# A change to a kernel

A Trainium2 kernel in raw Bass for eight cores. Each change is traced through the code before it is run; then its result is given, and at the end why.

## The inputs

From the reference program:

~~~python
kernel_name = 'mk_seq_preln_d1_jaxref_2048_a7bc33'
def setup_inputs(seed: int = 0):
    np.random.seed(seed)
    _w = jnp.asarray
    def _L0_attn_setup():
        import jax, jax.numpy as jnp
        import numpy as np
        import math
        B, T, D = (2, 2048, 2048)
        H, G, DQ, DV = (16, 4, 128, 128)
        REP = H // G
        ROPE_THETA = 10000.0
        def _rope(x):
            t = x.shape[2]
            inv_freq = 1.0 / ROPE_THETA ** (jnp.arange(0, DQ, 2, dtype=jnp.float32) / DQ)
            freqs = jnp.arange(t, dtype=jnp.float32)[:, None] * inv_freq[None, :]
            freqs = jnp.repeat(freqs, 2, axis=-1)
            cos, sin = (jnp.cos(freqs), jnp.sin(freqs))
            x2 = x.reshape(*x.shape[:-1], DQ // 2, 2)
            rot = jnp.stack([-x2[..., 1], x2[..., 0]], axis=-1).reshape(x.shape)
            return x * cos + rot * sin
        def _alibi(t):
            slopes = 2.0 ** (-jnp.arange(1, H + 1, dtype=jnp.float32) * 8.0 / H)
            pos = jnp.arange(t, dtype=jnp.float32)
            diff = jnp.abs(pos[:, None] - pos[None, :])
            return -diff[None, :, :] * slopes[:, None, None]
        key = jax.random.key(seed)
        ks = jax.random.split(key, 5)
        s = 0.02
        return {'hidden_states': jax.random.normal(ks[0], (B, T, D), jnp.float32), 'Wq': jax.random.normal(ks[1], (D, H * DQ), jnp.float32) * s, 'Wk': jax.random.normal(ks[2], (D, G * DQ), jnp.float32) * s, 'Wv': jax.random.normal(ks[3], (D, G * DV), jnp.float32) * s, 'Wo': jax.random.normal(ks[4], (H * DV, D), jnp.float32) * s, 'bo': jnp.zeros((D,), jnp.float32)}
    _L0_attn_in = _L0_attn_setup()
    def _L0_ffn_setup():
        import jax, jax.numpy as jnp
        import numpy as np
        GROUP_SIZE = 64
        def ternary_quant(w_fp32, g=GROUP_SIZE):
            w = w_fp32.astype(jnp.bfloat16)
            w_g = w.reshape(-1, g)
            scale = jnp.clip(jnp.mean(jnp.abs(w_g), axis=-1, keepdims=True), 1e-08, None)
            q = jnp.clip(jnp.round(w_g / scale), -1, 1)
            w_hat = (q * scale).reshape(w.shape)
            return w + jax.lax.stop_gradient(w_hat - w)
        def rms_norm(x):
            eps = jnp.finfo(x.dtype).eps.astype(jnp.float32)
            xf = x.astype(jnp.float32)
            inv = jax.lax.rsqrt(jnp.mean(xf * xf, axis=-1, keepdims=True) + eps)
            return (xf * inv).astype(x.dtype)
        key = jax.random.key(seed)
        k1, k2, k3 = jax.random.split(key, 3)
        B, S, D = (2, 2048, 2048)
        H = 4 * D
        x = jax.random.normal(k1, (B, S, D), dtype=jnp.float32).astype(jnp.bfloat16)
        w_gate_up = jax.random.normal(k2, (2 * H, D), dtype=jnp.float32) * 0.02
        w_proj = jax.random.normal(k3, (D, H), dtype=jnp.float32) * 0.02
        return {'x': x, 'w_gate_up': w_gate_up, 'w_proj': w_proj}
    _L0_ffn_in = _L0_ffn_setup()
    _d = {
        "L0_attn_hidden_states": _L0_attn_in["hidden_states"],
        "L0_attn_Wq": _L0_attn_in["Wq"],
        "L0_attn_Wk": _L0_attn_in["Wk"],
        "L0_attn_Wv": _L0_attn_in["Wv"],
        "L0_attn_Wo": _L0_attn_in["Wo"],
        "L0_attn_bo": _L0_attn_in["bo"],
        "L0_ffn_w_gate_up": _L0_ffn_in["w_gate_up"],
        "L0_ffn_w_proj": _L0_ffn_in["w_proj"],
    }
    _x0 = _d["L0_attn_hidden_states"]
    _d["L0_attn_hidden_states"] = jax.random.normal(jax.random.fold_in(jax.random.key(seed), 1), (2, 4096, 2048), dtype=_x0.dtype)
    del _x0
    return _d
~~~

## The kernel

This version passes the check below. Parts that the changes do not touch are left out, as marked.

~~~python
import numpy as np
import ml_dtypes
from contextlib import ExitStack
import concourse.bass as bass
import concourse.mybir as mybir
F32 = mybir.dt.float32
BF16 = mybir.dt.bfloat16
AF = mybir.ActivationFunctionType
ALU = mybir.AluOpType
AX = mybir.AxisListType
BF = ml_dtypes.bfloat16
SOFTCAP = 30.0
ROPE_THETA = 10000.0
LN_EPS = 1e-5
RMS_EPS = float(np.finfo(np.float32).eps)
SCALE_MIN = float(np.float32(BF(1e-8)))
T, D, H, G, HFF = 4096, 2048, 16, 4, 8192
DC = D // 128
NT, NCH = T // 128, T // 512
ORDER = (0, 2, 3, 4, 1, 5, 6, 7)
NSTEP = 144
NSLOT = 8
OWN = 128 * NSLOT
GW = G * 128
REP = H // G
# ... lines 26 to 28 left out
NBLK = NB1 + DC * 4
BASE = 16512
KB = 1024
CS = 1.0 / (SOFTCAP * float(np.sqrt(128.0)))
SLOPES = [float(np.float32(2.0) ** np.float32(-(h + 1) * 8.0 / H)) for h in range(H)]
def tiles_of(lane):
    return [lane + 4 * k for k in range(8)] + [t for t in range(NT) if t % 4 != lane]
def quad(b):
    return (b, 8 + 3 * b, 9 + 3 * b, 10 + 3 * b)
def wo_dc(n):
    return n if n < DC else 2 * DC - 1 - n
def wo_slot(n):
    return n % 6 if n < DC else (wo_slot(2 * DC - 1 - n) if n < DC + 6 else wo_slot(n - 6))
def wo_loaded(n):
    return n < DC or n >= DC + 6
def wo_count(n):
    return sum(1 for k in range(n + 1) if wo_loaded(k) and wo_slot(k) == wo_slot(n))
GROUPS = ([(blk, tc) for tc in range(2) for blk in range(4)]
          + [(blk, tc) for blk in range(4, NB1) for tc in range(2)])
def done(blk):
    if blk < 4:
        return 5 + blk
    return 2 * blk + 2 if blk < NB1 else 2 * NB1 + blk - NB1 + 1
def gate_count(blk, tc):
    return blk + 1 + tc if blk >= 4 else 2 * tc + blk // 2 + 1
def up_count(blk, tc):
    return blk + tc if blk >= 5 else 2 * tc + blk // 2 + 1
def chunk_items(ci, kinds):
    return [(kind, ci, i) for kind in kinds for i in range(4)]
ITEMS = (chunk_items(0, "TKV") + [("Q", 0, h) for h in range(8)] + chunk_items(1, "TKV")
         + [("Q", 0, h) for h in range(8, 16)] + chunk_items(2, "TKV") + chunk_items(3, "TKV")
         + chunk_items(4, "TKV") + [("Q", 4, h) for h in range(16)]
         + chunk_items(5, "TKV") + chunk_items(6, "TKV") + chunk_items(7, "TKV"))
NPRE = 32
SHARE = [4, 8, 8]
for n_items, n_steps in ((12, 8), (40, 28), (12, 20), (12, 24)):
    SHARE += [n_items * (i + 1) // n_steps - n_items * i // n_steps for i in range(n_steps)]
SHARE += [0] * (NSTEP - len(SHARE))
STEPS = [(k, g, b) for k in range(NSLOT) for g in range(G) for b in range(k + 1)]
def place(item):
    return ITEMS.index(item)
def ended(item):
    return sum(1 for it in ITEMS[:place(item) + 1] if it[0] != "T")
def roped(item):
    return sum(1 for it in ITEMS[:place(item)] if it[0] in "KQ")
def valued(item):
    return sum(1 for it in ITEMS[:place(item)] if it[0] == "V")
def queried(item):
    return sum(1 for it in ITEMS[:place(item)] if it[0] == "Q")
def first_bank(item):
    return sum(2 if it[0] == "T" else 1 for it in ITEMS[:place(item)])
BANK_USE = [(it, j) for it in ITEMS for j in range(2 if it[0] == "T" else 1)]
def head_place(i, m):
    return 4 * (i + 1) // (m + 1)
def diagonals(n):
    return sum(1 for k, g, b in STEPS[:n + 1] if k == b)
def x_slot(n):
    return n % 4 if n < 8 else n % 2
def x_count(n):
    return sum(1 for m in range(n + 1) if x_slot(m) == x_slot(n))
def x_before(n):
    return max([m for m in range(n) if x_slot(m) == x_slot(n)], default=-1)
def host_inputs(ins):
    x = np.ascontiguousarray(np.asarray(ins["x"], dtype=np.float32))
    inv = (1.0 / ROPE_THETA ** (np.arange(0, 128, 2, dtype=np.float64) / 128))
    split = np.concatenate([np.arange(0, 128, 2), np.arange(1, 128, 2)])
    wk = np.asarray(ins["Wk"], dtype=np.float32).reshape(DC, 128, G, 128)[:, :, :, split]
    wkt = np.ascontiguousarray(wk.transpose(1, 0, 2, 3)).reshape(128, DC * GW)
    wv = np.asarray(ins["Wv"], dtype=np.float32).reshape(DC, 128, GW)
    wvt = np.ascontiguousarray(wv.transpose(1, 0, 2)).reshape(128, DC * GW)
    wq = np.asarray(ins["Wq"], dtype=np.float32).reshape(DC, 128, H, 128)[:, :, :, split]
    wqt = np.ascontiguousarray(wq.transpose(2, 1, 0, 3)).reshape(H * 128, DC * 128)
    abias = np.zeros((128, H * 8), dtype=np.float32)
    for h in range(H):
        for b in range(8):
            abias[:, h * 8 + b] = np.float32(
                np.float64(CS) * np.float64(SLOPES[h]) * (b * -512.0))
    bo_fm = np.ascontiguousarray(np.asarray(ins["bo"], dtype=np.float32).reshape(128, DC))
    wo = np.asarray(ins["Wo"], dtype=np.float32).reshape(H, 128, 128, DC)
    wot = np.ascontiguousarray(wo.transpose(3, 1, 0, 2)).reshape(DC * 128, H * 128)
    w1 = np.asarray(ins["w_gate_up"], dtype=np.float32).reshape(2, 4, 128, 16, 128, 16)
    w1t = w1.transpose(1, 3, 0, 4, 5, 2).reshape(NB1 * 128, D)
    w2 = np.asarray(ins["w_proj"], dtype=np.float32).reshape(128, DC, 4, 128, 16)
    w2t = w2.transpose(1, 2, 3, 4, 0).reshape(DC * 4 * 128, 2048)
    wt = np.concatenate([w1t, w2t], axis=0)
    p = np.arange(128, dtype=np.int64)
    in_maps = []
    for c in range(8):
        b, lane = c // 4, c % 4
        tiles = np.array(tiles_of(lane))
        order = (tiles[:, None] * 128 + p[None, :]).reshape(-1)
        qall = order[:OWN]
        xs = x[b][order, :]
# ... lines 122 to 124 left out
        near = np.array([tiles[t] - tiles[0] for t in quad(0)])
        dist = (128 * near[None, :, None] + p[:, None, None] - p[None, None, :]).reshape(128, 512)
        in_maps.append(dict(
            x_all=xs, wq=wqt, wk=wkt, wv=wvt,
            wo=wot, bo_fm=bo_fm, wt=wt,
            cos_fm=cos_fm, sin_fm=sin_fm,
            ident=np.eye(128, dtype=BF), ones_sq=np.ones((128, 128), dtype=BF),
            blk4=np.kron(np.eye(32, dtype=np.float32), np.ones((4, 4), dtype=np.float32)).astype(BF),
            x_ofm=np.ascontiguousarray(
                xs[:OWN, :].T.reshape(128, DC, OWN).transpose(1, 0, 2)).reshape(D, OWN),
            abias=abias, dist=dist.astype(np.float32), causal=(dist <= 0).astype(BF),
        ))
    return in_maps
def assemble(results):
    out = np.empty((2, T, D), dtype=np.float32)
    for c in range(8):
        b, lane = c // 4, c % 4
        qall = (np.array(tiles_of(lane)[:NSLOT])[:, None] * 128 + np.arange(128)[None, :]).reshape(-1)
        out[b, qall, :] = results[c]["out_fm"].reshape(DC, 128, OWN).transpose(2, 1, 0).reshape(OWN, D)
    return out
SEMS = ("const wkv atab taba tabb xt0 xt1 xt2 xt3 wq0 wq1 wq2 bns bna half vareps rstd lnout ltp levac proj rope vevac "
        "qk stt tanh expo mask pv cevac dcopy recip ctx "
        "wo0 wo1 wo2 wo3 wo4 wo5 xin0 xin1 xin2 xin3 womm wores x1copy x1sq x1stat s2small s2rs ln2 x1store "
        "raw0 raw1 raw2 raw3 wpart wtot wsc wabs wsgn wmask wmul wq grp gate up sq sqmm "
        "r2small r2ln r2rs x1ld0 x1ld1 oscale oadd out0 out1").split()
class Prog:
    pass
def build():
    nc = bass.Bass("TRN2", target_bir_lowering=False)
    P = Prog()
    P.nc = nc
    top = ExitStack()
    EI, EO = "ExternalInput", "ExternalOutput"
    ap = {}
    for n_, sh, dt_, kd in [
        ("x_all", [T, D], F32, EI),
        ("wq", [H * 128, DC * 128], F32, EI), ("wk", [128, DC * GW], F32, EI),
        ("wv", [128, DC * GW], F32, EI), ("wo", [H * 128, D], F32, EI),
        ("bo_fm", [128, DC], F32, EI),
        ("wt", [NBLK * 128, 2048], F32, EI), ("x_ofm", [D, OWN], F32, EI),
        ("cos_fm", [128, T], F32, EI), ("sin_fm", [128, T], F32, EI),
        ("ident", [128, 128], BF16, EI), ("ones_sq", [128, 128], BF16, EI), ("blk4", [128, 128], BF16, EI),
        ("abias", [128, H * 8], F32, EI), ("dist", [128, 512], F32, EI), ("causal", [128, 512], BF16, EI),
        ("out_fm", [D, OWN], F32, EO),
        ("x1s", [D, OWN], F32, "Internal"),
    ]:
        ap[n_] = nc.dram_tensor(n_, sh, dt_, kind=kd).ap()
    P.ap = ap
    P.s = {s: top.enter_context(nc.semaphore(s)) for s in SEMS}
    P.pq = top.enter_context(nc.psum_tensor("pq4", [128, 2048], F32))
    P.p4 = top.enter_context(nc.psum_tensor("pf4t", [128, 512], F32))
    P.p5 = top.enter_context(nc.psum_tensor("pf5t", [128, 512], F32))
    P.p6 = top.enter_context(nc.psum_tensor("pf6t", [128, 512], F32))
    P.p7 = top.enter_context(nc.psum_tensor("pf7t", [128, 512], F32))
    b = {}
    P.b = b
    def at(off, name, shape, dtype):
        b[name] = nc.alloc_sbuf_tensor_at(name, shape, dtype, offset=BASE + off)
        size = shape[1] * (4 if dtype == F32 else 2)
        end = off + (size + 31) // 32 * 32
        assert BASE + end <= 229344, name
        return end
# ... lines 187 to 263 left out
def pf(P, i, tw=512):
    if i < 4:
        return P.pq[:, i * 512: i * 512 + tw]
    return (P.p4, P.p5, P.p6, P.p7)[i - 4][:, 0:tw]
def own(P, name, dc, tc):
    return P.b[name][:, dc * OWN + tc * 512: dc * OWN + tc * 512 + 512]
def key_tile(P, g, st):
    o = (st // 4) * 2048 + g * 512 + (st % 4) * 128
    return P.b["kfm"][:, o:o + 128]
def value_tile(P, st):
    o = (7 - st // 4) * 2048 + (st % 4) * 512
    return P.b["vtm"][:, o:o + 512]
def q_cols(P, k, g):
    o = k * 2048 + g * 512
    return P.b["qctx"][:, o:o + 512]
def ctx_half(P, hc, tc):
    return P.b["qctx"][:, tc * 8192:(tc + 1) * 8192].rearrange("p (k f) -> p k f", f=2048)[:, :, hc * 128:hc * 128 + 128]
def lnfm(P, ci):
    return P.b["lnfm1" if ci == 1 else "lnfm0"]
def probs(P, n, i):
    return P.b[f"pr{n % 2}"][:].rearrange("p (h k q) -> p h k q", h=4, k=4)[:, :, i, :]
def chunk(P, k, c):
    return P.b[f"aw{k % 4}"][:, c * 128:(c + 1) * 128]
def sum_bank(P, k):
    return pf(P, (6 if k < 4 else 4) + k % 2)
def pe_program(e, P):
    s, b, pq = P.s, P.b, P.pq
    ident, ones = b["ident_sb"], b["ones_sq_sb"]
    e.wait_ge(s["const"], 64)
    def wait_bank(u):
        if u >= 2:
            (kind, ci, i), j = BANK_USE[u - 2]
            if kind == "T":
                e.wait_ge(s["levac"], 2 * (4 * ci + i) + j + 1)
            elif kind == "V":
                e.wait_ge(s["vevac"], valued((kind, ci, i)) + 1)
            else:
                e.wait_ge(s["rope"], 4 * roped((kind, ci, i)) + 3)
    def project(item):
        kind, ci, i = item
        u = first_bank(item)
        ln = lnfm(P, ci)
        if kind == "T":
            n = 4 * ci + i
            e.wait_ge(s["lnout"], n + 1)
            for j in range(2):
                wait_bank(u + j)
                tp = pf(P, 6 + (u + j) % 2).bitcast(BF16)
                for c in range(8):
                    m = e.transpose(tp[:, c * 128:(c + 1) * 128],
                                    b[f"ln1tm{n % 2}"][:, (8 * j + c) * 128:(8 * j + c + 1) * 128], ident[:])
                m.then_inc(s["ltp"], 1)
            return
        bank = pf(P, 6 + u % 2)
        wait_bank(u)
        if kind == "Q":
            n = queried(item)
            e.wait_ge(s[f"wq{n % 3}"], 16 * (n // 3 + 1))
            for dc in range(DC):
                m = e.matmul(bank, b[f"wqh{n % 3}"][:, dc * 128:(dc + 1) * 128], ln[:, dc * 512:(dc + 1) * 512],
                             start=(dc == 0), stop=(dc == DC - 1))
        elif kind == "K":
            if i == 0:
                e.wait_ge(s["levac"], 8 * ci + 8)
                e.wait_ge(s["wkv"], 32)
            for dc in range(DC):
                m = e.matmul(bank, b["wkb"][:, dc * GW + i * 128: dc * GW + i * 128 + 128],
                             ln[:, dc * 512:(dc + 1) * 512], start=(dc == 0), stop=(dc == DC - 1))
        else:
            for dc in range(DC):
                m = e.matmul(bank, ln[:, dc * 512 + i * 128: dc * 512 + i * 128 + 128],
                             b["wvb"][:, dc * GW:(dc + 1) * GW], start=(dc == 0), stop=(dc == DC - 1))
        m.then_inc(s["proj"], 1)
    def scores(n):
        k, g, bq = STEPS[n]
        if n:
            e.wait_ge(s["stt"], 4 * n)
        a = 4 if k >= 4 else 0
        e.wait_ge(s["rope"], 4 * roped(("Q", a, 4 * g + 3)) + 4)
        last = max(ORDER.index(st // 4) for st in quad(bq))
        e.wait_ge(s["rope"], 4 * roped(("K", last, g)) + 4)
        for i, st in enumerate(quad(bq)):
            m = e.matmul(pq[:, i * 512:(i + 1) * 512], key_tile(P, g, st), q_cols(P, k, g), start=True, stop=True)
        m.then_inc(s["qk"], 1)
    def weighted(n):
        k, g, bq = STEPS[n]
        if bq == k:
            e.wait_ge(s["mask"], 4 * diagonals(n))
        else:
            e.wait_ge(s["expo"], 4 * n + 4)
        if bq == 0 and n:
            e.wait_ge(s["cevac"], 4 * k + g)
            e.wait_ge(s["dcopy"], 4 * k + g)
        last = max(ORDER.index(st // 4) for st in quad(bq))
        e.wait_ge(s["vevac"], valued(("V", last, 3)) + 1)
        for i, st in enumerate(quad(bq)):
            first, end = bq == 0 and i == 0, bq == k and i == 3
            e.matmul(P.p4[:], value_tile(P, st)[:, g * 128:(g + 1) * 128], probs(P, n, i), start=first, stop=end)
        for i in range(4):
            first, end = bq == 0 and i == 0, bq == k and i == 3
            m = e.matmul(P.p5[:], ones[:], probs(P, n, i), start=first, stop=end)
        m.then_inc(s["pv"], 1)
    for item in ITEMS[:NPRE]:
        project(item)
    scores(0)
    at = NPRE
    for n in range(NSTEP):
        if n + 1 < NSTEP:
            scores(n + 1)
        for item in ITEMS[at:at + SHARE[n]]:
            project(item)
        at += SHARE[n]
        weighted(n)
    e.wait_ge(s["ctx"], 32)
    def block_sum(k):
        e.wait_ge(s["wabs"], k + 1)
        if k == 4:
            e.wait_ge(s["s2small"], 2)
        if k >= 2:
            e.wait_ge(s["wsc"], 2 * (k - 2) + 1)
        for c in range(4):
            m = e.matmul(sum_bank(P, k), b["blk4_sb"][:], b[f"aw{k % 4}"][:, c * 512:(c + 1) * 512],
                         start=(c == 0), stop=(c == 3))
        m.then_inc(s["wtot"], 1)
    def ln2_stat(n):
        tc, dc = divmod(n, DC)
        e.wait_ge(s["x1copy"], n + 1)
        if n == DC:
            e.wait_ge(s["wsc"], 8)
        e.matmul(pf(P, 4 + 2 * tc), b["ones_sq_sb"][:], b[f"x1b{n % 2}"][:], start=(dc == 0), stop=(dc == DC - 1))
        e.wait_ge(s["x1sq"], n + 1)
        e.matmul(pf(P, 5 + 2 * tc), b["ones_sq_sb"][:], b[f"x1q{n % 2}"][:], start=(dc == 0), stop=(dc == DC - 1)
                 ).then_inc(s["x1stat"], 1)
# ... lines 397 to 410 left out
    def square_sum(hc):
        e.wait_ge(s["sq"], hc + 1)
        if hc == 0:
            e.wait_ge(s["s2small"], 6)
        for tc in range(2):
            m = e.matmul(pf(P, 6 + tc), b["ones_sq_sb"][:], b[f"sq{hc % 2}"][:, tc * 512: tc * 512 + 512],
                         start=(hc == 0), stop=(hc == NH2 - 1))
        m.then_inc(s["sqmm"], 1)
    for g, (blk, tc) in enumerate(GROUPS):
        if tc == 0 or blk < 4:
            e.wait_ge(s["wq"], blk + 1)
        if g < 4:
            e.wait_ge(s["wores"], 29 + g)
# ... lines 424 to 442 left out
    for k in range(NB1, NBLK):
        db, sb = divmod(k - NB1, 4)
        e.wait_ge(s["wq"], k + 1)
        if sb == 0:
            if db == 0:
# ... lines 448 to 464 left out
def act_program(e, P):
    s, b = P.s, P.b
    def project(item):
        kind, ci, i = item
        u = first_bank(item)
        if kind == "T":
            n = 4 * ci + i
            if i == 0 and ci >= 2:
                e.wait_ge(s["proj"], ended(ITEMS[place(item) - 1]))
            for j in range(2):
                e.wait_ge(s["ltp"], 2 * n + j + 1)
                e.copy(out=lnfm(P, ci)[:].rearrange("p (dc n) -> p dc n", n=512)
                       [:, 8 * j:8 * j + 8, i * 128:(i + 1) * 128],
                       in_=pf(P, 6 + (u + j) % 2).bitcast(BF16).rearrange("p (k n) -> p k n", n=128)
                       ).then_inc(s["levac"], 1)
        elif kind == "V":
            e.wait_ge(s["proj"], ended(item))
            e.activation(out=value_tile(P, 4 * ORDER[ci] + i), in_=pf(P, 6 + u % 2), func=AF.Copy
                         ).then_inc(s["vevac"], 1)
    def leave(n):
        k, g, bq = STEPS[n]
        e.wait_ge(s["pv"], n + 1)
        e.activation(out=q_cols(P, k, g), in_=P.p4[:], func=AF.Copy).then_inc(s["cevac"], 1)
        if n >= 1:
            e.wait_ge(s["ctx"], 4 * k + g)
        e.activation(out=b["dsb"][:], in_=P.p5[:], func=AF.Copy).then_inc(s["dcopy"], 1)
    for item in ITEMS[:NPRE]:
        project(item)
    e.wait_ge(s["atab"], 48)
    at = NPRE
    for n in range(NSTEP):
        k, g, bq = STEPS[n]
        items = ITEMS[at:at + SHARE[n]]
        at += SHARE[n]
        for h in range(4):
            for i, item in enumerate(items):
                if head_place(i, len(items)) == h:
                    project(item)
            c = (4 * g + h) * 8 + k - bq
            e.wait_ge(s["stt"], 4 * n + h + 1)
            e.activation(out=b[f"u{h}"][:], in_=b[f"u{h}"][:], func=AF.Tanh, scale=CS, bias=b["abias_sb"][:, c:c + 1]
                         ).then_inc(s["tanh"], 1)
            e.wait_ge(s["tanh"], 4 * n + h + 1)
            if n >= 2 and h == 0:
                e.wait_ge(s["pv"], n - 1)
            e.activation(out=b[f"pr{n % 2}"][:, h * 512:(h + 1) * 512], in_=b[f"u{h}"][:], func=AF.Exp, scale=SOFTCAP
                         ).then_inc(s["expo"], 1)
            if h == 1 and n and bq == 0:
                leave(n - 1)
    leave(NSTEP - 1)
    e.wait_ge(s["ctx"], 32)
    def weight_parts(k):
        e.wait_ge(s[f"raw{k % 4}"], 16 * (k // 4 + 1))
        if k >= 4:
            e.wait_ge(s["grp"], done(k - 4))
        e.activation(out=b[f"aw{k % 4}"][:], in_=b[f"raw{k % 4}"][:], func=AF.Abs).then_inc(s["wabs"], 1)
        e.wait_ge(s["wabs"], k + 1)
        e.activation(out=b[f"raw{k % 4}"][:], in_=b[f"raw{k % 4}"][:], func=AF.Sign).then_inc(s["wsgn"], 1)
    def half_rstd(tc):
        e.wait_ge(s["s2small"], 4 * tc + 4)
        e.activation(out=b["smr"][:], in_=b["smv"][:], func=AF.Ln).then_inc(s["s2rs"], 1)
        e.wait_ge(s["s2rs"], 2 * tc + 1)
        e.activation(out=b["smr"][:], in_=b["smr"][:], func=AF.Exp, scale=-0.5).then_inc(s["s2rs"], 1)
    def square(hc):
        e.wait_ge(s["up"], up_count(2 * hc + 1, 1))
        if hc >= 2:
            e.wait_ge(s["sqmm"], hc - 1)
        e.activation(out=b[f"sq{hc % 2}"][:], in_=b["hn"][:, hc * OWN:(hc + 1) * OWN], func=AF.Square
                     ).then_inc(s["sq"], 1)
    for n in range(2 * DC):
# ... lines 535 to 537 left out
        if n >= 2:
            e.wait_ge(s["x1stat"], n - 1)
        e.activation(out=b[f"x1b{n % 2}"][:], in_=x1, func=AF.Copy).then_inc(s["x1copy"], 1)
        e.activation(out=b[f"x1q{n % 2}"][:], in_=x1, func=AF.Square).then_inc(s["x1sq"], 1)
        if n in (3, 6, 9, 12):
            weight_parts(n // 3 - 1)
# ... lines 544 to 546 left out
    for g, (blk, tc) in enumerate(GROUPS):
        if blk % 2 == 0:
            hc = blk // 2
            e.wait_ge(s["grp"], g + 1)
            if hc == 12 and tc == 0:
                e.wait_ge(s["ln2"], 4 * DC)
                e.wait_ge(s["x1store"], 32 * DC)
            e.activation(out=own(P, "hn", hc, tc), in_=pf(P, g % 4), func=AF.Silu).then_inc(s["gate"], 1)
        if tc == 1:
            weight_parts(blk + 4)
            if blk % 2 == 0 and blk >= 2:
                square(blk // 2 - 1)
    for k in range(NB1, NBLK):
        if k == NB1 + 3:
            for tc in range(2):
                rb = b["rbc"][:, tc * 512: tc * 512 + 512]
                e.wait_ge(s["r2small"], tc + 1)
                e.activation(out=rb, in_=rb, func=AF.Ln).then_inc(s["r2ln"], 1)
                e.wait_ge(s["r2ln"], tc + 1)
                e.activation(out=rb, in_=rb, func=AF.Exp, scale=-0.5).then_inc(s["r2rs"], 1)
        if k + 4 < NBLK:
            weight_parts(k + 4)
        if k == NB1:
            square(k // 2 - 1)
def dve_program(e, P):
    s, b = P.s, P.b
    def group_scales(k):
        e.wait_ge(s["wtot"], k + 1)
        e.reduce_sum(b[f"wpart{k % 2}"][:].unsqueeze(2), sum_bank(P, k).rearrange("p (c j) -> p j c", c=4), axis=AX.X
                     ).then_inc(s["wpart"], 1)
        e.wait_ge(s["wpart"], k + 1)
        e.tensor_scalar(b[f"wsc{k % 4}"][:], b[f"wpart{k % 2}"][:], 1.0 / 64, SCALE_MIN, ALU.mult, ALU.max
                        ).then_inc(s["wsc"], 1)
        e.wait_ge(s["wsc"], 2 * k + 1)
        e.tensor_scalar(b[f"wth{k % 4}"][:], b[f"wsc{k % 4}"][:], 0.5, None, ALU.mult).then_inc(s["wsc"], 1)
    def ternary(k):
        a3 = b[f"aw{k % 4}"][:].rearrange("p (c j) -> p c j", c=16)
        e.wait_ge(s["wsc"], 2 * k + 2)
        e.wait_ge(s["wabs"], k + 1)
        e.tensor_tensor(a3, a3, b[f"wth{k % 4}"][:].unsqueeze(1).broadcast_to([128, 16, 128]), ALU.is_gt
                        ).then_inc(s["wmask"], 1)
        e.wait_ge(s["wmask"], k + 1)
        e.tensor_tensor(a3, a3, b[f"wsc{k % 4}"][:].unsqueeze(1).broadcast_to([128, 16, 128]), ALU.mult
                        ).then_inc(s["wmul"], 1)
        e.wait_ge(s["wmul"], k + 1)
        e.wait_ge(s["wsgn"], k + 1)
        e.tensor_mul(b[f"aw{k % 4}"][:], b[f"aw{k % 4}"][:], b[f"raw{k % 4}"][:]).then_inc(s["wq"], 1)
    def x_stats(n):
        x, st, mv = b[f"xt{x_slot(n)}"], b[f"bst{n % 2}"], b[f"mv{n % 4}"]
        e.wait_ge(s[f"xt{x_slot(n)}"], 16 * x_count(n))
        if n >= 2:
            e.wait_ge(s["bna"], n - 1)
        if n >= 4:
            e.wait_ge(s["lnout"], n - 3)
        for c in range(4):
            e.bn_stats(st[:, 6 * c:6 * c + 6], x[:, 512 * c:512 * c + 512]).then_inc(s["bns"], 1)
        e.wait_ge(s["bns"], 4 * n + 4)
        e.bn_aggr(mv[:], st[:]).then_inc(s["bna"], 1)
    def x_normal(n):
        e.wait_ge(s["rstd"], n + 1)
        if n >= 2:
            e.wait_ge(s["ltp"], 2 * (n - 2) + 2)
        e.tensor_scalar(b[f"ln1tm{n % 2}"][:], b[f"xt{x_slot(n)}"][:], b[f"mv{n % 4}"][:, 0:1], b[f"rs{n % 4}"][:],
                        ALU.subtract, ALU.mult).then_inc(s["lnout"], 1)
    def project(item):
        kind, ci, i = item
        if kind == "T":
            n = 4 * ci + i
            if n + 2 < NT:
                x_normal(n + 2)
            if n + 3 < NT:
                x_stats(n + 3)
            return
        if kind == "V":
            return
        r = roped(item)
        c = ORDER[ci]
        cos, sin = (b["cosa"], b["sina"]) if c < 2 else (b["cosb"], b["sinb"])
        ps = pf(P, 6 + first_bank(item) % 2)
        if kind == "K" and i == 0:
            e.wait_ge(s["taba" if c < 2 else "tabb"], 32 * (c + 1 if c < 2 else c - 1))
        e.wait_ge(s["proj"], ended(item))
        if r:
            e.wait_ge(s["rope"], 4 * r)
        e.tensor_tensor(b["rt1"][:], ps, cos[:], ALU.mult).then_inc(s["rope"], 1)
        e.tensor_tensor(b["rt2"][0:64, :], ps[64:128, :], sin[64:128, :], ALU.mult).then_inc(s["rope"], 1)
        e.tensor_tensor(b["rt2"][64:128, :], ps[0:64, :], sin[0:64, :], ALU.mult).then_inc(s["rope"], 1)
        e.wait_ge(s["rope"], 4 * r + 3)
        if kind == "K":
            o = c * 2048 + i * 512
            e.tensor_tensor(b["kfm"][:, o:o + 512], b["rt1"][:], b["rt2"][:], ALU.add).then_inc(s["rope"], 1)
        else:
            q4 = (b["qctx"][:, c * 8192:(c + 1) * 8192].rearrange("p (k f) -> p k f", f=2048)
                  [:, :, i * 128:(i + 1) * 128])
            e.tensor_tensor(q4, b["rt1"][:].rearrange("p (k n) -> p k n", n=128),
                            b["rt2"][:].rearrange("p (k n) -> p k n", n=128), ALU.add).then_inc(s["rope"], 1)
    def shift(n, h):
        k, g, bq = STEPS[n]
        e.wait_ge(s["qk"], n + 1)
        if n:
            e.wait_ge(s["expo"], 4 * n - 3 + h)
        e.scalar_tensor_tensor(b[f"u{h}"][:].rearrange("p (k q) -> p k q", q=128),
                               b["dist_sb"][:].rearrange("p (k q) -> p k q", q=128), SLOPES[4 * g + h],
                               P.pq[:].rearrange("p (k f) -> p k f", f=512)[:, :, h * 128:(h + 1) * 128],
                               ALU.mult, ALU.add).then_inc(s["stt"], 1)
    def divide(n):
        k, g, bq = STEPS[n]
        e.wait_ge(s["dcopy"], 4 * k + g + 1)
        e.reciprocal(b["dsb"][:], b["dsb"][:]).then_inc(s["recip"], 1)
        e.wait_ge(s["recip"], 4 * k + g + 1)
        e.tensor_tensor(q_cols(P, k, g), q_cols(P, k, g), b["dsb"][:], ALU.mult).then_inc(s["ctx"], 1)
    x_stats(0)
    x_normal(0)
    x_stats(1)
    x_normal(1)
    x_stats(2)
    for item in ITEMS[:NPRE]:
        project(item)
    e.wait_ge(s["atab"], 48)
    for h in range(4):
        shift(0, h)
    at = NPRE
    for n in range(NSTEP):
        k, g, bq = STEPS[n]
        items = ITEMS[at:at + SHARE[n]]
        at += SHARE[n]
        for h in range(4):
            for i, item in enumerate(items):
                if head_place(i, len(items)) == h:
                    project(item)
            if bq == k:
                pr = b[f"pr{n % 2}"][:, h * 512:(h + 1) * 512]
                e.wait_ge(s["expo"], 4 * n + h + 1)
                e.tensor_tensor(pr, pr, b["causal_sb"][:], ALU.mult).then_inc(s["mask"], 1)
            if n + 1 < NSTEP:
                shift(n + 1, h)
        if n and bq == 0:
            divide(n - 1)
    divide(NSTEP - 1)
    def half_moments(tc):
        k = 4 * tc
        e.wait_ge(s["x1stat"], DC * (tc + 1))
        if tc:
            e.wait_ge(s["ln2"], 2 * DC)
        e.tensor_scalar(b["smm"][:], pf(P, 4 + 2 * tc), 1.0 / D, None, ALU.mult).then_inc(s["s2small"], 1)
        e.tensor_scalar(b["smv"][:], pf(P, 5 + 2 * tc), 1.0 / D, LN_EPS, ALU.mult, ALU.add).then_inc(s["s2small"], 1)
        e.wait_ge(s["s2small"], k + 1)
        e.tensor_mul(b["smr"][:], b["smm"][:], b["smm"][:]).then_inc(s["s2small"], 1)
        e.wait_ge(s["s2small"], k + 3)
        e.tensor_sub(b["smv"][:], b["smv"][:], b["smr"][:]).then_inc(s["s2small"], 1)
    def normalize(tc, dc):
        i = DC * tc + dc
        e.wait_ge(s["s2rs"], 2 * tc + 2)
        if i >= 2:
            e.wait_ge(s["ln2"], 2 * i - 2)
        e.tensor_tensor(b[f"tmpw{i % 2}"][:], own(P, "x1", dc, tc), b["smm"][:], ALU.subtract).then_inc(s["ln2"], 1)
        e.wait_ge(s["ln2"], 2 * i + 1)
        e.tensor_tensor(own(P, "ln2x", dc, tc), b[f"tmpw{i % 2}"][:], b["smr"][:], ALU.mult).then_inc(s["ln2"], 1)
    for n in range(2 * DC):
        dc, tc = wo_dc(n), n // DC
        if n < DC and n % 4 == 0:
            e.wait_ge(s[f"xin{n // 4}"], 16)
        e.wait_ge(s["womm"], n + 1)
# ... lines 710 to 720 left out
    for dc in range(12, DC):
        normalize(0, dc)
    half_moments(1)
    for dc in range(DC):
        normalize(1, dc)
    def gated(blk, tc):
        h = own(P, "hn", blk // 2, tc)
        g = GROUPS.index((blk, tc))
        e.wait_ge(s["grp"], g + 1)
        e.wait_ge(s["gate"], gate_count(blk - 1, tc))
        e.tensor_mul(h, h, pf(P, g % 4)).then_inc(s["up"], 1)
# ... lines 732 to 734 left out
    for k in range(4, NBLK + 4):
# ... lines 736 to 743 left out
        if k == NB1 + 5:
            e.wait_ge(s["sqmm"], NH2)
            e.wait_ge(s["grp"], done(NB1 - 1))
            for tc in range(2):
                e.tensor_scalar(b["rbc"][:, tc * 512: tc * 512 + 512], pf(P, 6 + tc), 1.0 / HFF, RMS_EPS,
                                ALU.mult, ALU.add).then_inc(s["r2small"], 1)
        if k >= NB1 + 6 and (k - NB1 - 6) % 4 == 0:
            db = (k - NB1 - 6) // 4
            for tc in range(2):
# ... lines 753 to 756 left out
                if n >= 2:
                    e.wait_ge(s[f"out{n % 2}"], 16 * (n // 2))
                e.tensor_tensor(ob[:], pf(P, 2 * (db % 2) + tc), b["rbc"][:, tc * 512: tc * 512 + 512], ALU.mult
                                ).then_inc(s["oscale"], 1)
                e.wait_ge(s[f"x1ld{db % 2}"], 16 * (db // 2 + 1))
                e.wait_ge(s["oscale"], n + 1)
                e.tensor_add(ob[:], ob[:], b[f"x1l{db % 2}"][:, tc * 512: tc * 512 + 512]).then_inc(s["oadd"], 1)
def pool_program(e, P):
    s, b, ap = P.s, P.b, P.ap
    def load_wq(n):
        h = n % H
        if n >= 3:
            e.wait_ge(s["proj"], ended([it for it in ITEMS if it[0] == "Q"][n - 3]))
        e.dma_start(out=b[f"wqh{n % 3}"][:], in_=ap["wq"][h * 128:(h + 1) * 128, :]).then_inc(s[f"wq{n % 3}"], 16)
    def x_rstd(n):
        e.wait_ge(s["bna"], n + 1)
        if n >= 4:
            e.wait_ge(s["lnout"], n - 3)
        e.tensor_scalar(b[f"rs{n % 4}"][:], b[f"mv{n % 4}"][:, 1:2], LN_EPS, None, ALU.add).then_inc(s["vareps"], 1)
        e.wait_ge(s["vareps"], n + 1)
        e.tensor_tensor(b[f"rs{n % 4}"][:], b[f"rs{n % 4}"][:], b["mhalf"][:], ALU.pow).then_inc(s["rstd"], 1)
    e.memset(b["mhalf"][:], -0.5).then_inc(s["half"], 1)
    e.wait_ge(s["half"], 1)
    e.dma_start(out=b["wkb"][:], in_=ap["wk"]).then_inc(s["wkv"], 16)
    x_rstd(0)
    x_rstd(1)
    e.dma_start(out=b["wvb"][:], in_=ap["wv"]).then_inc(s["wkv"], 16)
    x_rstd(2)
    for n in range(3):
        load_wq(n)
    for item in ITEMS:
        kind, ci, i = item
        if kind == "T" and 4 * ci + i + 3 < NT:
            x_rstd(4 * ci + i + 3)
        if kind == "Q" and 1 <= queried(item) < 2 * H - 2:
            load_wq(queried(item) + 2)
    def load_wo(n):
        if n >= 6:
            e.wait_ge(s["womm"], n - 5)
        dc = wo_dc(n)
        e.dma_start(out=b[f"wob{wo_slot(n)}"][:], in_=ap["wo"][dc * 128:(dc + 1) * 128, :]
                    ).then_inc(s[f"wo{wo_slot(n)}"], 16)
    def load_block(k):
        if k >= 4:
            e.wait_ge(s["wq"], k - 3)
        e.dma_start(out=b[f"raw{k % 4}"][:], in_=ap["wt"][k * 128:(k + 1) * 128, :]).then_inc(s[f"raw{k % 4}"], 16)
    e.wait_ge(s["proj"], ended(ITEMS[-1]))
    for n in range(4):
        load_wo(n)
    e.wait_ge(s["ctx"], 32)
    load_block(0)
    load_wo(4)
# ... lines 809 to 820 left out
def sp_program(e, P):
    s, b, ap = P.s, P.b, P.ap
    def load_x(n):
        if x_before(n) >= 0:
            e.wait_ge(s["lnout"], x_before(n) + 1)
        o = 512 * ORDER[n // 4] + 128 * (n % 4)
        e.dma_start(out=b[f"xt{x_slot(n)}"][:], in_=ap["x_all"][o:o + 128, :]).then_inc(s[f"xt{x_slot(n)}"], 16)
    def load_tables(ci):
        c = ORDER[ci]
        tab = "a" if c < 2 else "b"
        if c == 1:
            e.wait_ge(s["rope"], 4 * roped(("Q", 0, H - 1)) + 4)
        if c > 2:
            e.wait_ge(s["rope"], 4 * roped(("K", ORDER.index(c - 1), 3)) + 4)
        e.dma_start(out=b["cos" + tab][:], in_=ap["cos_fm"][:, c * 512:(c + 1) * 512]).then_inc(s["tab" + tab], 16)
        e.dma_start(out=b["sin" + tab][:], in_=ap["sin_fm"][:, c * 512:(c + 1) * 512]).then_inc(s["tab" + tab], 16)
    load_x(0)
    load_x(1)
    for src, dst in [("ident", "ident_sb"), ("blk4", "blk4_sb"), ("ones_sq", "ones_sq_sb"), ("bo_fm", "bo_fm_sb")]:
        e.dma_start(out=b[dst][:], in_=ap[src]).then_inc(s["const"], 16)
    load_x(2)
    load_tables(0)
    load_x(3)
    load_tables(1)
    for src in ("abias", "dist", "causal"):
        e.dma_start(out=b[src + "_sb"][:], in_=ap[src]).then_inc(s["atab"], 16)
    for n in range(4, NT):
        load_x(n)
        if n % 4 == 3 and n > 8:
            load_tables(n // 4)
    def store_out(db, tc):
        n = 2 * db + tc
        e.wait_ge(s["oadd"], n + 1)
        e.dma_start(out=ap["out_fm"][db * 128:(db + 1) * 128, tc * 512: tc * 512 + 512], in_=b[f"obuf{n % 2}"][:]
                    ).then_inc(s[f"out{n % 2}"], 16)
    e.wait_ge(s["ctx"], 32)
    for i in range(4):
        e.dma_start(out=b["x1"][:].rearrange("p (dc n) -> p dc n", n=OWN)[:, 4 * i:4 * i + 4, :],
                    in_=ap["x_ofm"][512 * i:512 * i + 512, :].rearrange("(dc p) n -> p dc n", p=128)
                    ).then_inc(s[f"xin{i}"], 16)
    for n in range(2 * DC):
        dc, tc = wo_dc(n), n // DC
        e.wait_ge(s["wores"], n + 1)
        e.dma_start(out=ap["x1s"][dc * 128:(dc + 1) * 128, tc * 512: tc * 512 + 512], in_=own(P, "x1", dc, tc)
                    ).then_inc(s["x1store"], 16)
    e.wait_ge(s["x1store"], 32 * DC)
    e.wait_ge(s["grp"], done(NB1 - 1))
    for db in range(DC):
        if db >= 2:
            e.wait_ge(s["oadd"], 2 * (db - 1))
        e.dma_start(out=b[f"x1l{db % 2}"][:], in_=ap["x1s"][db * 128:(db + 1) * 128, :]
                    ).then_inc(s[f"x1ld{db % 2}"], 16)
        if db >= 1:
# ... lines 874 to 897 left out
~~~

## The check

Each version is built for the chip and then run in the instruction-level simulator with its race detector on. The run must end, and the outputs must be finite and agree with the reference within bounds. A version can fail by a data race, a semaphore race, a deadlock, NaN or inf, wrong values, a read of memory that it has not written, or a refusal by the build. The simulator fills memory that was never written with NaN and refuses most reads of bytes that still belong to an earlier tile.

## Change 1, to the kernel above

~~~diff
--- before.py
+++ after.py
@@ -55,13 +55,14 @@
     return blk + tc if blk >= 5 else 2 * tc + blk // 2 + 1
 def chunk_items(ci, kinds):
     return [(kind, ci, i) for kind in kinds for i in range(4)]
-ITEMS = (chunk_items(0, "TKV") + [("Q", 0, h) for h in range(8)] + chunk_items(1, "TKV")
-         + [("Q", 0, h) for h in range(8, 16)] + chunk_items(2, "TKV") + chunk_items(3, "TKV")
+ITEMS = (chunk_items(0, "TK") + chunk_items(1, "TK") + chunk_items(0, "V") + chunk_items(1, "V")
+         + [("Q", 0, h) for h in range(16)] + chunk_items(2, "TKV") + chunk_items(3, "TKV")
          + chunk_items(4, "TKV") + [("Q", 4, h) for h in range(16)]
          + chunk_items(5, "TKV") + chunk_items(6, "TKV") + chunk_items(7, "TKV"))
-NPRE = 32
-SHARE = [4, 8, 8]
-for n_items, n_steps in ((12, 8), (40, 28), (12, 20), (12, 24)):
+NPRE = 28
+NFRONT = 4
+SHARE = [4, 4, 4, 12]
+for n_items, n_steps in ((12, 7), (40, 28), (12, 20), (12, 24)):
     SHARE += [n_items * (i + 1) // n_steps - n_items * i // n_steps for i in range(n_steps)]
 SHARE += [0] * (NSTEP - len(SHARE))
 STEPS = [(k, g, b) for k in range(NSLOT) for g in range(G) for b in range(k + 1)]
@@ -78,8 +79,9 @@
 def first_bank(item):
     return sum(2 if it[0] == "T" else 1 for it in ITEMS[:place(item)])
 BANK_USE = [(it, j) for it in ITEMS for j in range(2 if it[0] == "T" else 1)]
-def head_place(i, m):
-    return 4 * (i + 1) // (m + 1)
+def step_items(n):
+    first = NPRE + sum(SHARE[:n])
+    return ITEMS[first:first + SHARE[n]]
 def diagonals(n):
     return sum(1 for k, g, b in STEPS[:n + 1] if k == b)
 def x_slot(n):
@@ -93,7 +95,7 @@
     inv = (1.0 / ROPE_THETA ** (np.arange(0, 128, 2, dtype=np.float64) / 128))
     split = np.concatenate([np.arange(0, 128, 2), np.arange(1, 128, 2)])
     wk = np.asarray(ins["Wk"], dtype=np.float32).reshape(DC, 128, G, 128)[:, :, :, split]
-    wkt = np.ascontiguousarray(wk.transpose(1, 0, 2, 3)).reshape(128, DC * GW)
+    wkt = np.ascontiguousarray(wk.transpose(2, 1, 0, 3)).reshape(G * 128, D)
     wv = np.asarray(ins["Wv"], dtype=np.float32).reshape(DC, 128, GW)
     wvt = np.ascontiguousarray(wv.transpose(1, 0, 2)).reshape(128, DC * GW)
     wq = np.asarray(ins["Wq"], dtype=np.float32).reshape(DC, 128, H, 128)[:, :, :, split]
@@ -142,7 +144,7 @@
         qall = (np.array(tiles_of(lane)[:NSLOT])[:, None] * 128 + np.arange(128)[None, :]).reshape(-1)
         out[b, qall, :] = results[c]["out_fm"].reshape(DC, 128, OWN).transpose(2, 1, 0).reshape(OWN, D)
     return out
-SEMS = ("const wkv atab taba tabb xt0 xt1 xt2 xt3 wq0 wq1 wq2 bns bna half vareps rstd lnout ltp levac proj rope vevac "
+SEMS = ("const wk0 wk1 wk2 wk3 wv atab taba tabb xt0 xt1 xt2 xt3 wq0 wq1 wq2 bns bna half vareps rstd lnout ltp levac proj rope vevac "
         "qk stt tanh expo mask pv cevac dcopy recip ctx "
         "wo0 wo1 wo2 wo3 wo4 wo5 xin0 xin1 xin2 xin3 womm wores x1copy x1sq x1stat s2small s2rs ln2 x1store "
         "raw0 raw1 raw2 raw3 wpart wtot wsc wabs wsgn wmask wmul wq grp gate up sq sqmm "
@@ -158,7 +160,7 @@
     ap = {}
     for n_, sh, dt_, kd in [
         ("x_all", [T, D], F32, EI),
-        ("wq", [H * 128, DC * 128], F32, EI), ("wk", [128, DC * GW], F32, EI),
+        ("wq", [H * 128, DC * 128], F32, EI), ("wk", [G * 128, D], F32, EI),
         ("wv", [128, DC * GW], F32, EI), ("wo", [H * 128, D], F32, EI),
         ("bo_fm", [128, DC], F32, EI),
         ("wt", [NBLK * 128, 2048], F32, EI), ("x_ofm", [D, OWN], F32, EI),
@@ -325,11 +327,14 @@
         elif kind == "K":
             if i == 0:
                 e.wait_ge(s["levac"], 8 * ci + 8)
-                e.wait_ge(s["wkv"], 32)
+            if ci == 0:
+                e.wait_ge(s[f"wk{i}"], 16)
             for dc in range(DC):
-                m = e.matmul(bank, b["wkb"][:, dc * GW + i * 128: dc * GW + i * 128 + 128],
+                m = e.matmul(bank, b["wkb"][:, i * D + dc * 128: i * D + dc * 128 + 128],
                              ln[:, dc * 512:(dc + 1) * 512], start=(dc == 0), stop=(dc == DC - 1))
         else:
+            if ci == 0 and i == 0:
+                e.wait_ge(s["wv"], 16)
             for dc in range(DC):
                 m = e.matmul(bank, ln[:, dc * 512 + i * 128: dc * 512 + i * 128 + 128],
                              b["wvb"][:, dc * GW:(dc + 1) * GW], start=(dc == 0), stop=(dc == DC - 1))
@@ -366,13 +371,13 @@
     for item in ITEMS[:NPRE]:
         project(item)
     scores(0)
-    at = NPRE
     for n in range(NSTEP):
-        if n + 1 < NSTEP:
+        if NFRONT <= n < NSTEP - 1:
             scores(n + 1)
-        for item in ITEMS[at:at + SHARE[n]]:
+        for item in step_items(n):
             project(item)
-        at += SHARE[n]
+        if n < NFRONT:
+            scores(n + 1)
         weighted(n)
     e.wait_ge(s["ctx"], 32)
     def block_sum(k):
@@ -491,26 +496,31 @@
     for item in ITEMS[:NPRE]:
         project(item)
     e.wait_ge(s["atab"], 48)
-    at = NPRE
+    def expo(n, h):
+        e.wait_ge(s["tanh"], 4 * n + h + 1)
+        if n >= 2 and h == 0:
+            e.wait_ge(s["pv"], n - 1)
+        e.activation(out=b[f"pr{n % 2}"][:, h * 512:(h + 1) * 512], in_=b[f"u{h}"][:], func=AF.Exp, scale=SOFTCAP
+                     ).then_inc(s["expo"], 1)
     for n in range(NSTEP):
         k, g, bq = STEPS[n]
-        items = ITEMS[at:at + SHARE[n]]
-        at += SHARE[n]
         for h in range(4):
-            for i, item in enumerate(items):
-                if head_place(i, len(items)) == h:
-                    project(item)
             c = (4 * g + h) * 8 + k - bq
             e.wait_ge(s["stt"], 4 * n + h + 1)
             e.activation(out=b[f"u{h}"][:], in_=b[f"u{h}"][:], func=AF.Tanh, scale=CS, bias=b["abias_sb"][:, c:c + 1]
                          ).then_inc(s["tanh"], 1)
-            e.wait_ge(s["tanh"], 4 * n + h + 1)
-            if n >= 2 and h == 0:
-                e.wait_ge(s["pv"], n - 1)
-            e.activation(out=b[f"pr{n % 2}"][:, h * 512:(h + 1) * 512], in_=b[f"u{h}"][:], func=AF.Exp, scale=SOFTCAP
-                         ).then_inc(s["expo"], 1)
-            if h == 1 and n and bq == 0:
-                leave(n - 1)
+            if h:
+                expo(n, h - 1)
+            elif n > NFRONT:
+                expo(n - 1, 3)
+                for item in step_items(n - 1):
+                    project(item)
+        if n and bq == 0:
+            leave(n - 1)
+        if n <= NFRONT - 1 or n == NSTEP - 1:
+            expo(n, 3)
+            for item in step_items(n):
+                project(item)
     leave(NSTEP - 1)
     e.wait_ge(s["ctx"], 32)
     def weight_parts(k):
@@ -649,12 +659,14 @@
                                b["dist_sb"][:].rearrange("p (k q) -> p k q", q=128), SLOPES[4 * g + h],
                                P.pq[:].rearrange("p (k f) -> p k f", f=512)[:, :, h * 128:(h + 1) * 128],
                                ALU.mult, ALU.add).then_inc(s["stt"], 1)
-    def divide(n):
+    def divide(n, c):
         k, g, bq = STEPS[n]
+        part = b["dsb"][:, c * 128:(c + 1) * 128]
         e.wait_ge(s["dcopy"], 4 * k + g + 1)
-        e.reciprocal(b["dsb"][:], b["dsb"][:]).then_inc(s["recip"], 1)
-        e.wait_ge(s["recip"], 4 * k + g + 1)
-        e.tensor_tensor(q_cols(P, k, g), q_cols(P, k, g), b["dsb"][:], ALU.mult).then_inc(s["ctx"], 1)
+        e.reciprocal(part, part).then_inc(s["recip"], 1)
+        if c == 3:
+            e.wait_ge(s["recip"], 4 * (4 * k + g) + 4)
+            e.tensor_tensor(q_cols(P, k, g), q_cols(P, k, g), b["dsb"][:], ALU.mult).then_inc(s["ctx"], 1)
     x_stats(0)
     x_normal(0)
     x_stats(1)
@@ -665,24 +677,28 @@
     e.wait_ge(s["atab"], 48)
     for h in range(4):
         shift(0, h)
-    at = NPRE
     for n in range(NSTEP):
         k, g, bq = STEPS[n]
-        items = ITEMS[at:at + SHARE[n]]
-        at += SHARE[n]
+        if 2 <= n < NFRONT:
+            for c in range(4):
+                divide(n - 2, c)
+        if n < NFRONT:
+            for item in step_items(n):
+                project(item)
         for h in range(4):
-            for i, item in enumerate(items):
-                if head_place(i, len(items)) == h:
-                    project(item)
+            if n >= NFRONT and STEPS[n - 1][2] == 0:
+                divide(n - 2, h)
             if bq == k:
                 pr = b[f"pr{n % 2}"][:, h * 512:(h + 1) * 512]
                 e.wait_ge(s["expo"], 4 * n + h + 1)
                 e.tensor_tensor(pr, pr, b["causal_sb"][:], ALU.mult).then_inc(s["mask"], 1)
             if n + 1 < NSTEP:
                 shift(n + 1, h)
-        if n and bq == 0:
-            divide(n - 1)
-    divide(NSTEP - 1)
+        if n >= NFRONT:
+            for item in step_items(n):
+                project(item)
+    for h in range(4):
+        divide(NSTEP - 1, h)
     def half_moments(tc):
         k = 4 * tc
         e.wait_ge(s["x1stat"], DC * (tc + 1))
@@ -777,17 +793,24 @@
         e.tensor_tensor(b[f"rs{n % 4}"][:], b[f"rs{n % 4}"][:], b["mhalf"][:], ALU.pow).then_inc(s["rstd"], 1)
     e.memset(b["mhalf"][:], -0.5).then_inc(s["half"], 1)
     e.wait_ge(s["half"], 1)
-    e.dma_start(out=b["wkb"][:], in_=ap["wk"]).then_inc(s["wkv"], 16)
+    def load_wk(g):
+        e.dma_start(out=b["wkb"][:, g * D:(g + 1) * D], in_=ap["wk"][g * 128:(g + 1) * 128, :]
+                    ).then_inc(s[f"wk{g}"], 16)
     x_rstd(0)
     x_rstd(1)
-    e.dma_start(out=b["wvb"][:], in_=ap["wv"]).then_inc(s["wkv"], 16)
+    load_wk(0)
+    load_wk(1)
     x_rstd(2)
-    for n in range(3):
-        load_wq(n)
+    load_wk(2)
+    load_wk(3)
     for item in ITEMS:
         kind, ci, i = item
         if kind == "T" and 4 * ci + i + 3 < NT:
             x_rstd(4 * ci + i + 3)
+            if ci == 0 and i == 1:
+                e.dma_start(out=b["wvb"][:], in_=ap["wv"]).then_inc(s["wv"], 16)
+            if ci == 0 and i >= 1:
+                load_wq(i - 1)
         if kind == "Q" and 1 <= queried(item) < 2 * H - 2:
             load_wq(queried(item) + 2)
     def load_wo(n):
@@ -834,17 +857,18 @@
             e.wait_ge(s["rope"], 4 * roped(("K", ORDER.index(c - 1), 3)) + 4)
         e.dma_start(out=b["cos" + tab][:], in_=ap["cos_fm"][:, c * 512:(c + 1) * 512]).then_inc(s["tab" + tab], 16)
         e.dma_start(out=b["sin" + tab][:], in_=ap["sin_fm"][:, c * 512:(c + 1) * 512]).then_inc(s["tab" + tab], 16)
-    load_x(0)
-    load_x(1)
+    for n in range(4):
+        load_x(n)
     for src, dst in [("ident", "ident_sb"), ("blk4", "blk4_sb"), ("ones_sq", "ones_sq_sb"), ("bo_fm", "bo_fm_sb")]:
         e.dma_start(out=b[dst][:], in_=ap[src]).then_inc(s["const"], 16)
-    load_x(2)
     load_tables(0)
-    load_x(3)
+    e.wait_ge(s["wk2"], 16)
+    for n in range(4, 8):
+        load_x(n)
     load_tables(1)
     for src in ("abias", "dist", "causal"):
         e.dma_start(out=b[src + "_sb"][:], in_=ap[src]).then_inc(s["atab"], 16)
-    for n in range(4, NT):
+    for n in range(8, NT):
         load_x(n)
         if n % 4 == 3 and n > 8:
             load_tables(n // 4)
~~~

### Trace

1. The diff, hunk by hunk.
- `ITEMS` becomes T0 K0 T1 K1 V0 V1, Q0 0..15, then chunks 2 to 7 as before; `NPRE=28`, `NFRONT=4`, new `SHARE`.
- `head_place` goes, `step_items` comes.
- `wk` is laid out per group in host and DRAM, `[512, 2048]`; `wkv` becomes `wk0..3` and `wv`.
- PE: K and V waits, `wkb` columns, and `scores(n+1)` after the items for n<4.
- ACT: `expo` lags one head; items, `leave` and `expo(n,3)` move.
- DVE: `divide` in four parts of `dsb`, 4 `recip` per group, moved later; items move.
- Pool: `load_wk`, later `wvb` and `wqh` loads. SP: load order and a `wk2` wait.

2. Counts. ITEMS holds 24+16+12+12+12+16+36=128. SHARE sums to 4+4+4+12+12+40+12+12=100, and 28+100=128. Steps 0..2 take Q0 4-7, 8-11, 12-15; step 3 takes chunk 2; steps 4..10 chunk 3; 11..38 chunk 4, Q4 and chunk 5; 39..58 chunk 6; 59..82 chunk 7.

3. Does every score find its keys? `scores(0)` needs Q3 and K of chunk index 1 (tiles 8,9,10 are source chunk 2): both are inside NPRE. `scores(1)` needs Q7, projected in step 0 before it, because for n<4 PE runs `scores(n+1)` after the items. `scores(5)`, block quad(1)=(1,11,12,13), needs chunk index 2, projected in step 3. Step 14 (k=2, b=2) needs index 3, done by step 10. `scores(40)` needs Q4, done by 38. Step 44 is the first b=4 and needs index 5, done by 38. Chunk 7 is finished by step 82; k=6 starts at 84. The V waits follow the same indices.

4. wk layout. `wk.transpose(2,1,0,3)` gives (G,128,DC,128), reshaped [512,2048]. `load_wk(g)` fills `wkb[:, g*2048:(g+1)*2048]`, and PE reads `i * D + dc * 128`: group i, chunk dc. 4*2048=8192 equals the old DC*GW. The DMA casts F32 on the Pool queue, where the Trainium skill's DMA page puts casts. PE waits `wk{i}` at 16 for ci 0, one DMA per semaphore. V waits `wv` at 16 before its first use.

5. Do V0 and Q0 still read chunk 0 after T1? `lnfm` sends only ci 1 to `lnfm1`; `lnfm0` is next written by T2, whose ACT copy waits `proj` for the item before it, Q0 15. `first_bank`, `ended`, `roped` and `valued` are computed from the new list, so `wait_bank` follows it. The SBUF layout lines are left out; `lnfm1` is finished inside NPRE in both versions.

6. Startup. SP loads x 0..3, then constants and tables, then waits `wk2`. Pool issues `load_wk(2)` after `x_rstd(2)`, which needs `bna` 3, hence only x 0..2. No cycle. Pool at T(0,1) runs `x_rstd(4)`, needing `x_stats(4)` and load 4: `lnout` 1 and `wk2`, both reachable. The `wvb` and first three `wqh` loads have no waits. `load_wq(17)` waits for Q14 before `x_rstd(11)`; DVE wants rstd 12 only at T(2,1), after Q15. `load_tables(2)` waits K1's rope and comes after `load_x(11)`, which T(2,0) needs. That closes.

7. Front steps, ACT against DVE. n=0: DVE ropes Q4-7, then mask(0,h) waits `expo` h+1. ACT does tanh 0, tanh 1, expo 0, tanh 2, expo 1, tanh 3, expo 2, expo 3. shift(1,h) waits `qk` 2 from `scores(1)`, which follows the items and needs `stt` 4. n=1: ACT `leave(0)` waits `pv` 1, whose `weighted(0)` waits mask 4. n=2: DVE `divide(0)` waits `dcopy` 1, then ACT `leave(1)` waits `ctx` 1. n=3: `divide(1)` waits `dcopy` 2, `leave(2)` waits `ctx` 2. PE step 3 runs chunk 2 after `weighted(2)`, which waits cevac 2 and dcopy 2 from `leave(1)`. ACT reaches its T copies after `leave(2)`. No cycle.

8. Could the switch at n=4 deadlock? DVE n=4 runs divide(2,h) then shift(5,h). shift(5,2) waits `expo` 19, which ACT gives after tanh(4,3). divide(2,3) gives `ctx` 3; ACT `leave(3)` waits `pv` 4 and `ctx` 3, then tanh(5,0) uses shift(5,0), then expo(4,3) gives `expo` 20, which shift(5,3) awaits. It closes. At n=5, divide(3,h) waits `dcopy` 4, from `leave(3)` already passed.

9. Is each expo issued once? expo(n,3) for n=0..3 at its own end; n=4 skips the lag since `n > NFRONT` is false; expo(4,3) comes in step 5; expo(142,3) in step 143, and expo(143,3) at its end. The items of 0..3 go with their own step and those of 4..142 with the next.

10. Middle trip. At n≥5, mask(n,3) waits expo(n,3), which follows tanh(n+1,0), fed by shift(n+1,0) from DVE's h=0; that waits `qk` n+2 from `scores(n+1)`, placed before PE's items and `weighted(n)`. Before it, `leave(n-1)` needs `pv` n, already passed by PE, and `ctx` of earlier groups: for group size k+1≥2 the earlier divide lies in DVE step n-k, at most n-1. PE's items then need ACT's and DVE's items, both reached without `weighted(n)`.

11. Divide coverage and buffers. The triggers are n=2, 3, then each n with STEPS[n-1] at b=0: divides 0, 1, 2, 3, 5, 7 and so on, ending with 143. `recip` counts 4 per group; the c==3 wait `4*(4k+g)+4` covers all four parts before the product reads `dsb`. The next `leave` rewrites `dsb` only after `ctx`, and `q_cols` is written after `pv`, when PE has read it. 32 groups give `ctx` 32.

12. Memory reuse. `u{h}`: shift(n+1,h) waits `expo` 4n+1+h, exactly expo(n,h). `pr`: expo(n,0) waits `pv` n-1, so `weighted(n-2)` has read it. p4 and p5: `weighted(n)` at b=0 waits cevac and dcopy of the earlier group, which also keeps ACT and PE off one bank, the collision the Trainium skill's PSUM page describes. Banks 6 and 7 are handed over by `wait_bank`.

13. Forecast. The riskiest new accesses are the late `dsb` reciprocal parts; `e.wait_ge(s["ctx"], 4 * k + g)` in `leave` and the `recip` wait close them, and the n=4 handover has an order. No fault was found; what remains is the unprinted SBUF layout and lines. A pass is expected.

Verdict before the run: it passes the check (chance of passing: 88 in 100).

### Result

The version passed the check. It also gave the right result on a Trainium2 chip.

## Why change 1 passed

A near version deadlocked:

~~~text
DeadlockException: Deadlock detected!
simulate(): machine quiescent with 5 timeline(s) still parked — deadlock:
  Core 0: DVE waits for PE, PE waits for ACT, ACT waits for DVE.
  Core 0: DVE is stuck at I-18332 (EventSemaphore, just before kernel.py:619): ltp (Sem122) is 18 and must be >= 20. PE I-943 (Matmult, kernel.py:315) would add 1, but comes 8 instructions after I-935, where PE is stuck; 45 more instructions would add to it.
[cut]
~~~

From that version to this one:

~~~diff
--- before.py
+++ after.py
@@ -680,9 +680,12 @@
     for n in range(NSTEP):
         k, g, bq = STEPS[n]
+        if 2 <= n < NFRONT:
+            for c in range(4):
+                divide(n - 2, c)
         if n < NFRONT:
             for item in step_items(n):
                 project(item)
         for h in range(4):
-            if n >= 2 and STEPS[n - 1][2] == 0:
+            if n >= NFRONT and STEPS[n - 1][2] == 0:
                 divide(n - 2, h)
             if bq == k:
~~~

The easiest place to break is DVE step 3, the first step with T items (chunk index 2). In the near version `divide(1)` sat inside the head loop, behind `project(item)` for those items.

Counted from the code:
- For T(2,1), `x_normal(11)` waits `ltp` 2*(11-2)+2 = 20.
- PE's transposes for it first wait for the bank used by T(2,0): `levac` 17.
- ACT reaches T(2,0)'s copies only after `leave(2)`, which waits `ctx` 2.
- `ctx` 2 comes from `divide(1)`, queued on DVE behind `x_normal(11)`.

The message fits: `ltp` is 18 and must be 20, DVE waits for PE, PE for ACT, ACT for DVE. The printed part names neither PE's wait nor ACT's; by this count they are `levac` 17 and `ctx` 2.

The passing version has `if 2 <= n < NFRONT:` with `divide(n - 2, c)` ahead of the items. `divide(1)` needs only `dcopy` 2, from `leave(1)`, so `ctx` 2 arrives, `leave(2)` ends and the copies run. From n=4 on, DVE's items follow the head loop, so the divide comes first there too.

The deciding rule comes from the code: an engine's waits hold everything later in its own stream. The run on the chip gave the right result.

The trace in hindsight. Step 7 decided it: `divide(1)` gives `ctx` 2, `leave(2)` takes it, and "ACT reaches its T copies after `leave(2)`". It did not spell out the link that makes the divide's place matter, DVE's wait for `ltp` 20 inside the step's items, and step 13 named the late `dsb` parts as riskiest and mentioned the n=4 handover, but not this place. Recounting steps 2, 3, 8, 9, 11 and 12 gives the same numbers. Step 4's cast and step 5's buffers rested on left-out allocation lines; the passing run and the right result on the chip remove the doubt that step 13 left about the unprinted layout.

To carry over. When work is moved within one engine's stream, list every wait in the items it now follows and trace each through the other engines, to see whether any needs the moved work's own increment, especially in the first steps whose order differs from the steady loop.
